# One shared seven-bank PSUM ring for scores, row-max pieces, projections and transposes in the attention phase

A Trainium2 kernel in raw Bass, reviewed for correctness before it was run.

## The reference

~~~python
import numpy as np
import jax
import jax.numpy as jnp
def _softmax(x, axis=-1):
    return jax.nn.softmax(x, axis=axis)
def _gelu(x):
    return jax.nn.gelu(x, approximate=True)
def _silu(x):
    return jax.nn.silu(x)
def _sigmoid(x):
    return jax.nn.sigmoid(x)
def _layernorm(x, axis=-1, eps=1e-05):
    m = jnp.mean(x, axis=axis, keepdims=True)
    v = jnp.var(x, axis=axis, keepdims=True)
    return (x - m) / jnp.sqrt(v + eps)
def _scatter_add(tgt, idx, src, axis=0):
    return tgt.at[idx].add(src)
def _segment_sum(src, seg, n):
    return jax.ops.segment_sum(src, seg, n)
kernel_name = 'mk_sandwich_d1_jaxref_r4_7a4c79'
def setup_inputs(seed: int=0):
    np.random.seed(seed)
    _w = jnp.asarray
    def _L0_attn_setup():
        import jax, jax.numpy as jnp
        import numpy as np
        B, N, D = (8, 256, 256)
        H = 16
        HD = D // H
        key = jax.random.key(seed)
        ks = jax.random.split(key, 5)
        s = 0.02
        return {'x': jax.random.normal(ks[0], (B, N, D), dtype=jnp.float32), 'w_attn': jax.random.normal(ks[1], (D, 3 * D), dtype=jnp.float32) * s, 'b_attn': jnp.zeros((3 * D,), dtype=jnp.float32), 'w_proj': jax.random.normal(ks[2], (D, D), dtype=jnp.float32) * s, 'b_proj': jnp.zeros((D,), dtype=jnp.float32)}
    _L0_attn_in = _L0_attn_setup()
    def _L0_ffn_setup():
        import jax, jax.numpy as jnp
        import numpy as np
        D_IN, D_HID = (256, 1024)
        def _ternary(key, shape):
            return jax.random.randint(key, shape, -1, 2).astype(jnp.float32)
        def _tlin(x, w, s):
            return jnp.einsum('bsi,oi->bso', x, w) * s
        key = jax.random.key(seed)
        ks = jax.random.split(key, 12)
        inv = lambda fan: 1.0 / np.sqrt(fan).astype(np.float32)
        return {'x': jax.random.normal(ks[0], (4, 512, D_IN), dtype=jnp.float32), 'w1_w': _ternary(ks[1], (D_HID, D_IN)), 'w1_s': jax.random.uniform(ks[2], (D_HID,), dtype=jnp.float32) * inv(D_IN), 'w2_w': _ternary(ks[3], (D_HID, D_IN)), 'w2_s': jax.random.uniform(ks[4], (D_HID,), dtype=jnp.float32) * inv(D_IN), 'h1_w': _ternary(ks[5], (D_HID, D_HID)), 'h1_s': jax.random.uniform(ks[6], (D_HID,), dtype=jnp.float32) * inv(D_HID), 'h2_w': _ternary(ks[7], (D_HID, D_HID)), 'h2_s': jax.random.uniform(ks[8], (D_HID,), dtype=jnp.float32) * inv(D_HID), 'w3_w': _ternary(ks[9], (D_IN, D_HID)), 'w3_s': jax.random.uniform(ks[10], (D_IN,), dtype=jnp.float32) * inv(D_HID)}
    _L0_ffn_in = _L0_ffn_setup()
    _d = {'L0_attn_x': _L0_attn_in['x'], 'L0_attn_w_attn': _L0_attn_in['w_attn'], 'L0_attn_b_attn': _L0_attn_in['b_attn'], 'L0_attn_w_proj': _L0_attn_in['w_proj'], 'L0_attn_b_proj': _L0_attn_in['b_proj'], 'L0_ffn_w1_w': _L0_ffn_in['w1_w'], 'L0_ffn_w1_s': _L0_ffn_in['w1_s'], 'L0_ffn_w2_w': _L0_ffn_in['w2_w'], 'L0_ffn_w2_s': _L0_ffn_in['w2_s'], 'L0_ffn_h1_w': _L0_ffn_in['h1_w'], 'L0_ffn_h1_s': _L0_ffn_in['h1_s'], 'L0_ffn_h2_w': _L0_ffn_in['h2_w'], 'L0_ffn_h2_s': _L0_ffn_in['h2_s'], 'L0_ffn_w3_w': _L0_ffn_in['w3_w'], 'L0_ffn_w3_s': _L0_ffn_in['w3_s']}
    _x0 = _d['L0_attn_x']
    _d['L0_attn_x'] = jax.random.normal(jax.random.fold_in(jax.random.key(seed), 1), (1, 4096, 256), dtype=_x0.dtype)
    del _x0
    return _d
def reference(L0_attn_x, L0_attn_w_attn, L0_attn_b_attn, L0_attn_w_proj, L0_attn_b_proj, L0_ffn_w1_w, L0_ffn_w1_s, L0_ffn_w2_w, L0_ffn_w2_s, L0_ffn_h1_w, L0_ffn_h1_s, L0_ffn_h2_w, L0_ffn_h2_s, L0_ffn_w3_w, L0_ffn_w3_s):
    def _L0_attn_ref(x, w_attn, b_attn, w_proj, b_proj):
        import jax, jax.numpy as jnp
        import numpy as np
        B, N, D = (8, 256, 256)
        H = 16
        HD = D // H
        b, n, d = x.shape
        hd = d // H
        scale = hd ** (-0.5)
        qkv = x @ w_attn + b_attn
        q, k, v = jnp.split(qkv, 3, axis=-1)
        q = q.reshape(b, n, H, hd).transpose(0, 2, 1, 3)
        k = k.reshape(b, n, H, hd).transpose(0, 2, 1, 3)
        v = v.reshape(b, n, H, hd).transpose(0, 2, 1, 3)
        logits = jnp.einsum('bhqd,bhkd->bhqk', q, k) * scale
        causal = jnp.tril(jnp.ones((n, n), dtype=bool))
        logits = jnp.where(causal[None, None, :, :], logits, -jnp.inf)
        weights = jax.nn.softmax(logits, axis=-1)
        out = jnp.einsum('bhqk,bhkd->bhqd', weights, v)
        out = out.transpose(0, 2, 1, 3).reshape(b, n, d)
        return out @ w_proj + b_proj
    def _L0_ffn_ref(x, w1_w, w1_s, w2_w, w2_s, h1_w, h1_s, h2_w, h2_s, w3_w, w3_s):
        import jax, jax.numpy as jnp
        import numpy as np
        D_IN, D_HID = (256, 1024)
        def _ternary(key, shape):
            return jax.random.randint(key, shape, -1, 2).astype(jnp.float32)
        def _tlin(x, w, s):
            return jnp.einsum('bsi,oi->bso', x, w) * s
        h = jax.nn.silu(_tlin(x, w1_w, w1_s)) * _tlin(x, w2_w, w2_s)
        h = jax.nn.gelu(_tlin(h, h1_w, h1_s), approximate=False)
        h = jax.nn.gelu(_tlin(h, h2_w, h2_s), approximate=False)
        return _tlin(h, w3_w, w3_s)
    x = L0_attn_x
    x = x + _layernorm(_L0_attn_ref(_layernorm(x, axis=-1), L0_attn_w_attn, L0_attn_b_attn, L0_attn_w_proj, L0_attn_b_proj), axis=-1)
    x = x + _layernorm(_L0_ffn_ref(_layernorm(x, axis=-1), L0_ffn_w1_w, L0_ffn_w1_s, L0_ffn_w2_w, L0_ffn_w2_s, L0_ffn_h1_w, L0_ffn_h1_s, L0_ffn_h2_w, L0_ffn_h2_s, L0_ffn_w3_w, L0_ffn_w3_s), axis=-1)
    return x
_drawn_inputs = setup_inputs
def setup_inputs(seed=0):
    import zlib
    import numpy as np
    out = dict(_drawn_inputs(seed))
    spreads = {'L0_attn_b_attn': (0.0, 0.1), 'L0_attn_b_proj': (0.0, 0.1)}
    factors = {}
    for name, (base, spread) in spreads.items():
        noise = np.random.default_rng([zlib.crc32(name.encode()), seed]).standard_normal(out[name].shape)
        drawn = base * np.exp(spread * noise) if base else spread * noise
        out[name] = jnp.asarray(drawn.astype(out[name].dtype))
    for name, factor in factors.items():
        out[name] = (out[name] * factor).astype(out[name].dtype)
    return out
~~~

## The kernel before

This version passed the check below.

Parts that the change does not touch are left out, as marked.

~~~python
from contextlib import ExitStack
import concourse.bass as bass
from concourse import mybir
F32 = mybir.dt.float32
BF = mybir.dt.bfloat16
FR = mybir.dt.float32r
I32 = mybir.dt.int32
ALU = mybir.AluOpType
ACT = mybir.ActivationFunctionType
AX = mybir.AxisListType
T = 4096
D = 256
H = 16
HD = 16
F = 1024
CW = 512
NC = T // CW
GH = 4
NG = H // GH
SLOTS = 4
PBN = 8
LSTEP = 3
ORDERS = [[0, 1, 2, 3, 4, 5, 6, 7], [6, 0, 7, 1, 5, 2, 4, 3],
          [3, 4, 2, 5, 1, 7, 0, 6], [7, 6, 5, 4, 3, 2, 1, 0]]
RATE = 1.5
LEAD = 6.0
LEAD_END = 9.0
PIECE = 1.2
STB = [0, 1, 2]
MXB = [3, 5]
OUB = 7
PAHEAD = 4
MARGIN = 3
TURN = 2
TURN_LEAD = 3.5
NEG = -1.0e30
EPS = 1e-5
KPART = [0, 0, 1]
QPART = [0, 1, 0]
ROWS = 48
UNITS = [(g, c) for g in range(NG) for c in ORDERS[g]]
NU = len(UNITS)
LENGTH = [4 * c + 4 for _, c in UNITS]
BEGIN = [sum(LENGTH[:u]) for u in range(NU + 1)]
STEPS = BEGIN[NU]
PIECES = [2 * GH * (c + 1) for _, c in UNITS]
PBEGIN = [sum(PIECES[:u]) for u in range(NU + 1)]
MASKED = [2 * sum(k >= 4 * c for _, c in UNITS[:u] for k in range(4 * c + 4)) for u in range(NU)]
ORDER = list(range(NC - 1, -1, -1))
AHEAD_CALLS, CHUNK_CALLS = 13, 7
SPLIT_FROM = 84
# ... lines 52 to 86 left out
DUE = row_max_times()
# ... lines 88 to 96 left out
ROWS_AT = rows_at()
# ... lines 98 to 152 left out
def build(nc, x, w_attn, b_attn, b_qk, w_proj, b_proj, w1t, w1_s, w2t, w2_s, h1t, h1_s, h2t, h2_s,
          w3t, w3_s, ident, out):
    scr = nc.dram_tensor("qk_parts", (2, 2 * D, T), F32, kind="Internal").ap()
    mscr = nc.dram_tensor("row_max", (NG * NC, 2, GH * CW), F32, kind="Internal").ap()
    oscr = nc.dram_tensor("attn_out", (D, T), F32, kind="Internal").ap()
    dscr = nc.dram_tensor("attn_den", (NC, H, CW), F32, kind="Internal").ap()
    rscr = nc.dram_tensor("attn_rec", (NC, H, CW), F32, kind="Internal").ap()
    h2hi = nc.dram_tensor("h2_hi", (F, F), F32, kind="Internal").ap()
    lows = {n: nc.dram_tensor(f"low_{n}", shape, F32, kind="Internal").ap()
# ... lines 162 to 164 left out
    with ctx:
        def sb(name, shape, dt=F32):
            return ctx.enter_context(nc.sbuf_tensor(name, shape, dt))
        def sem(name):
            return ctx.enter_context(nc.semaphore(name))
        base = -(-nc.sbuf_base // 32) * 32
        sb("area", [128, 18432 + 16384 + 8192 + 8704])
        def at(name, first, n, dt=F32):
            return nc.alloc_sbuf_tensor_at(name, [128, n], dt, offset=base + 4 * first)
        A0, A1, A2, A3 = 0, 18432, 18432 + 16384, 18432 + 16384 + 8192
# ... lines 175 to 178 left out
        V = at("V", A3, 8704)[:, :].rearrange("p (t h d) -> p t h d", t=T // 128, h=H)
# ... lines 180 to 207 left out
        ps = ctx.enter_context(nc.psum_tensor("ps", [128, 8, 512], F32))
        KS = ks[:, :].rearrange("p (b h t) -> p b h t", b=2, h=2)
        QS = qs[:, :].rearrange("p (s h t) -> p s h t", s=SLOTS, h=2)
        PB = pb[:, :].rearrange("p (n t) -> p n t", n=PBN)
# ... lines 212 to 218 left out
        INX = [b[0] for b in bufs]
        INT = [b[1] for b in bufs]
        TP = [b[2] for b in bufs]
        OB = tail[:, 2048:3072].rearrange("p (b t) -> p b t", b=2)
# ... lines 223 to 227 left out
        WP = tail[:, 0:512].rearrange("p (k n) -> p k n", k=2)
# ... lines 229 to 233 left out
        RD = [tail[:, 800 + 64 * i:864 + 64 * i] for i in range(2)]
        STG = [tail[:, 1024 + 512 * i:1536 + 512 * i] for i in range(2)]
        LO = wst[:, 0:512]
        HI = wst[:, 512:1024]
        XX = [late3[:, 1024 * b:1024 + 1024 * b].rearrange("p (i d) -> p i d", i=4)
              for b in range(2)]
        YY = late3[:, 2048:3072].rearrange("p (i d) -> p i d", i=4)
        OT = late3[:, 3072:4096].rearrange("p (k t) -> p k t", k=2)
        ZZ = late3[:, 3072:4096].rearrange("p (i d) -> p i d", i=4)
        BP = late3[:, 4096:4352]
        DN = tail[:, 2048:3072].rearrange("p (k t) -> p k t", k=2)
        DN0 = late3[:, 1024:2048].rearrange("p (k t) -> p k t", k=2)
        SG = [tail[:, 1024 + 512 * b:1536 + 512 * b] for b in range(2)]
        XT = [[xtr[:, 2048 * b + 1024 * i:2048 * b + 1024 * i + 1024].rearrange(
            "p (k t) -> p k t", k=2) for i in range(2)] for b in range(2)]
        HA = [har[:, 4096 * i:4096 * i + 4096].rearrange("p (k t) -> p k t", k=8) for i in range(2)]
        HB = [hbr[:, 4096 * i:4096 * i + 4096].rearrange("p (k t) -> p k t", k=8) for i in range(2)]
        WL = wlr[:, :]
# ... lines 252 to 323 left out
        NSC = 4 * STEPS
        NS = 44
# ... lines 326 to 332 left out
        def split_tiles():
            n = 0
            for name, src, res in (("w1", w1t, W1), ("w2", w2t, W2), ("h1", h1t, H1),
                                   ("h2", h2t, None), ("w3", w3t, W3)):
                K, N = src.shape
                kk, nn = max(1, 512 // N), min(512, N)
                for k in range(0, K // 128, kk):
                    for j in range(0, N, nn):
                        yield n, name, src, res, kk, slice(k, k + kk), slice(j, j + nn)
                        n += 1
        def part(a, ks, js):
            return a.rearrange("(k p) n -> p k n", p=128)[:, ks, js]
        bank_of = {}
        def tensor_program(e):
            w = Lane(e)
            ring_free = [(s_c, 5)] * len(MXB)
            taken = 0
            def take(what):
                nonlocal taken
                r = taken % len(MXB)
                taken += 1
                bank_of[what] = ps[:, MXB[r]:MXB[r] + 2, :]
                w.wait_ge(*ring_free[r])
                return r, bank_of[what]
            def turned(c):
                for _ in range(12):
                    yield
                w.wait_ge(s_id, 16)
                w.wait_ge(s_xn, 4 * c + 4)
                r, bank = take(("turn", c))
                for k in range(2):
                    for i in range(4):
                        mm_ = e.transpose(bank[:, k, 128 * i:128 * i + 128],
                                          INX[c % 2][:, i, 128 * k:128 * k + 128], idf[:, :])
                mm_.then_inc(s_tr, 1)
                ring_free[r] = (s_xt, c + 1)
                yield
            def projected(c):
                for kind, f in stages():
                    if kind == "qk":
                        w.wait_ge(s_xt, c + 1)
                        w.wait_ge(s_w, 48)
                        r, bank = take(("qk", c, f))
                        ring_free[r] = (s_hi, 4 * c + f + 1)
                        for k in range(2):
                            mm_ = e.matmul(bank[:, 0, :], wa[:, k, 128 * f:128 * f + 128],
                                           INT[c % 2][:, k, :], start=(k == 0), stop=(k == 1))
                        mm_.then_inc(s_qk, 1)
                    if kind == "v":
                        r, bank = take(("v", c, f))
                        ring_free[r] = (s_ve, 4 * c + f + 2)
                        for i in (f, f + 1):
                            for k in range(2):
                                mm_ = e.matmul(bank[:, i % 2, 0:D], INT[c % 2][:, k, 128 * i:128 * i + 128],
                                               wa[:, k, 2 * D:3 * D], start=(k == 0),
                                               stop=(k == 1))
                            mm_.then_inc(s_v, 1)
                    yield
            def pieces():
                n = 0
                for u, (g, c) in enumerate(UNITS):
                    for p in range(2):
                        for qt in range(4):
                            for k in range(c + 1):
                                wide = CW if k < c else 128 * (qt + 1)
                                w.wait_ge(s_ql[u % SLOTS], 96 * (u // SLOTS + 1))
                                w.wait_ge(s_kl[g], 96 * (k + 1))
                                r, bank = take(("piece", n))
                                for j in range(2):
                                    rows = slice(64 * j, 64 * j + ROWS)
                                    mm_ = e.matmul(
                                        bank[:, j, 0:wide],
                                        QS[rows, u % SLOTS, p, 128 * qt:128 * qt + 128],
                                        KS[rows, g % 2, p, CW * k:CW * k + wide], start=True,
                                        stop=k < c, tile_position=(64 * j, 0))
                                if k == c:
                                    w.wait_ge(s_c, 11)
                                    w.wait_ge(s_g, 5)
                                    for pick, first in ((pick_a, wide - 128), (pick_b, wide - 64)):
                                        for j in range(2):
                                            rows = slice(64 * j, 64 * j + 64)
                                            mm_ = e.matmul(
                                                bank[:, j, first:first + 64], pick[rows, :],
                                                tri[rows, :], start=False, stop=pick is pick_b,
                                                tile_position=(64 * j, 0))
                                mm_.then_inc(s_ap, 1)
                                n += 1
                                ring_free[r] = (s_mx, n)
                                if n in ROWS_AT:
                                    v = ROWS_AT[n]
                                    r, bank = take(("rows", v))
                                    w.wait_ge(s_ms, 3 * v + 1)
                                    e.transpose(bank[0:16, 0, 0:128], mm[:, :],
                                                idf[:, :]).then_inc(s_mt, 1)
                                    ring_free[r] = (s_ms, 3 * v + 3)
                                yield
            def front_a(n, take):
                yield
                yield
                for i in range(4):
                    w.wait_ge(s_on, 2 * n + 2)
                    w.wait_ge(s_wl, 96)
                    r, bank = take(("proj", n, i))
                    for k in range(2):
                        mm_ = e.matmul(bank[:, 0, 0:D], OT[:, k, 128 * i:128 * i + 128],
                                       WP[:, k, :], start=(k == 0), stop=(k == 1))
                    mm_.then_inc(s_pj, 1)
                    yield r, (s_y, 4 * n + i + 1)
            def values(step, u, kt):
                g, c = UNITS[u]
                off = 128 * max(0, kt - 4 * c)
                w.wait_ge(s_ex, 4 * step + 4)
                if kt >= 4 * c:
                    w.wait_ge(s_pm, MASKED[u] + 2 * (kt - 4 * c) + 2)
                w.wait_ge(s_oc, u)
                w.wait_ge(s_ve, 4 * (kt // 4) + 4)
                for h in range(GH):
                    mm_ = e.matmul(ps[32 * h:32 * h + HD + 1, OUB, off:CW],
                                   V[:, kt, GH * g + h, :], PB[:, (4 * step + h) % PBN, off:CW],
                                   start=(kt == 0), stop=(kt == 4 * c + 3),
                                   tile_position=(0, 32 * h))
                mm_.then_inc(s_pv, 1)
            chunks, maxima = inputs(turned, projected), pieces()
            def beat(n):
                for kind in turns[n]:
                    next(chunks if kind == "c" else maxima)
            early = iter(())
            def early_front():
                for _ in range(12 + 14):
                    yield
                for said in front_a(0, take):
                    if said:
                        ring_free[said[0]] = said[1]
                    yield
            step = 0
            late = None
            for u, (g, c) in enumerate(UNITS):
                for kt in range(LENGTH[u]):
                    beat(3 * step)
                    off = 128 * max(0, kt - 4 * c)
                    for p in range(2):
                        w.wait_ge(s_mr[u % SLOTS], 32 * (u // SLOTS + 1))
                        w.wait_ge(s_ql[u % SLOTS], 96 * (u // SLOTS + 1))
                        w.wait_ge(s_kl[g], 96 * (kt // 4 + 1))
                        n = 4 * step + 2 * p
                        for j in range(2):
                            rows = slice(64 * j, 64 * j + ROWS + 2)
                            if n + j >= len(STB):
                                w.wait_ge(s_ex, n + j + 1 - len(STB))
                            mm_ = e.matmul(ps[:, STB[(n + j) % len(STB)], off:CW],
                                           KS[rows, g % 2, p, 128 * kt:128 * kt + 128],
                                           QS[rows, u % SLOTS, p, off:CW], start=True,
                                           stop=True, tile_position=(64 * j, 0))
                            mm_.then_inc(s_sT, 1)
                        beat(3 * step + p + 1)
                    if late is not None:
                        values(*late)
                    late = (step, u, kt)
                    step += 1
                    if u == NU - 4 and kt == 0:
                        w.wait_ge(s_fl, 1)
                        r, bank = take("flag")
                        e.matmul(bank[0:1, 0, 0:1], accs[:, :], one[:, :], start=True,
                                 stop=True).then_inc(s_fl, 1)
                        ring_free[r] = (s_fl, 3)
                        early = early_front()
                    next(early, None)
                    if u > NU - 4:
                        next(early, None)
            for _ in early:
                pass
            values(*late)
            w.wait_ge(s_ex, NSC)
            w.wait_ge(s_oc, NU)
            for r in range(len(MXB)):
                w.wait_ge(*ring_free[r])
        def tensor_late(e, general):
            w = Lane(e)
            free8 = [None] * 8
            taken = 0
            lows_used = 0
            def take(what):
                nonlocal taken
                r = taken % 8
                taken += 1
                bank_of[what] = ps[:, r, :]
                if free8[r]:
                    w.wait_ge(*free8[r])
                return r, bank_of[what]
            def low(nk, wide):
                nonlocal lows_used
                lows_used += 1
                return WL[:, 0:nk * wide].rearrange("p (k n) -> p k n", k=nk)
            def front_b(n):
                for k in range(2):
                    w.wait_ge(s_yr, 4 * n + 4)
                    r, bank = take(("back", n, k))
                    for i in range(4):
                        mm_ = e.transpose(bank[:, 128 * i:128 * i + 128],
                                          YY[:, i, 128 * k:128 * k + 128], idf[:, :])
                    mm_.then_inc(s_t3, 1)
                    free8[r] = (s_c4, 2 * n + k + 1)
            def front_a(n):
                yield
                yield
                for i in range(4):
                    w.wait_ge(s_on, 2 * n + 2)
                    r, bank = take(("proj", n, i))
                    for k in range(2):
                        mm_ = e.matmul(bank[:, 0:D], OT[:, k, 128 * i:128 * i + 128], WP[:, k, :],
                                       start=(k == 0), stop=(k == 1))
                    mm_.then_inc(s_pj, 1)
                    free8[r] = (s_y, 4 * n + i + 1)
                    yield
            def product(what, W, m, src, nk, ready):
                r, bank = take(what)
                ms = slice(128 * m, 128 * m + 128)
                if general:
                    rest = low(nk, 128)
                for k in range(nk):
                    w.wait_ge(*ready(k))
                    e.matmul(bank, W[:, k, ms], src[0][:, k, :], start=(k == 0), stop=False)
                    if general:
# ... lines 556 to 558 left out
                        if k == nk - 1:
                            mm_.then_inc(s_wf, 1)
                    mm_ = e.matmul(bank, W[:, k, ms], src[1][:, k, :], start=False,
                                   stop=(k == nk - 1))
                mm_.then_inc(s_mm, 1)
                return r
            front_b(0)
            w.wait_ge(s_wl, 96)
            for n in range(NC):
# ... lines 568 to 590 left out
                for i in range(4):
                    r, bank = take(("w3", n, i))
                    isl = slice(128 * i, 128 * i + 128)
                    for k in range(8):
# ... lines 595 to 599 left out
                        if general:
# ... lines 601 to 603 left out
                            if k % 4 == 3:
                                mm_.then_inc(s_wf, 1)
                        mm_ = e.matmul(bank[:, 0:D], HA[1][:, k, isl], W3[:, k, :], start=False,
                                       stop=(k == 7))
                    mm_.then_inc(s_l4, 1)
                    free8[r] = (s_z, 4 * n + i + 1)
        def vector_program(e):
            w = Lane(e)
            norms = 0
            def norm_steps(tiles):
# ... lines 614 to 624 left out
                e.tensor_scalar(ve[:, :], mv[:, :, 0:2].rearrange("p i c -> p c i")[:, 1, :], EPS,
                                None, ALU.add).then_inc(s_vv, 1)
                yield
                yield
            e.memset(half[:, :], -0.5).then_inc(s_c, 1)
            e.memset(one[:, :], 1.0).then_inc(s_c, 1)
            e.memset(pick_a[:, :], 0.0).then_inc(s_c, 1)
            e.memset(pick_b[:, :], 0.0).then_inc(s_c, 1)
            e.memset(ps[:, OUB, :], 0.0).then_inc(s_c, 1)
            w.wait_ge(s_id, 16)
            w.wait_ge(s_c, 4)
            for f in (0, 64):
                rows = slice(f, f + 64)
                e.tensor_copy(pick_a[rows, 0:63], idf[rows, f:f + 63]).then_inc(s_c, 1)
                e.tensor_copy(pick_b[rows, 0:64], idf[rows, f + 63:f + 64].to_broadcast(
                    [64, 64])).then_inc(s_c, 1)
                e.tensor_copy(pick_b[rows, 64:127], idf[rows, f:f + 63]).then_inc(s_c, 1)
            def turned(c):
                X = INX[c % 2]
# ... lines 644 to 652 left out
            def projected(c):
                b = c % 2
                for kind, f in stages():
                    if kind == "v":
                        for i in (f, f + 1):
                            w.wait_ge(s_v, 4 * c + i + 1)
                            w.wait_ge(s_w, 48)
                            w.wait_ge(s_g, 8)
                            e.tensor_tensor(
                                V[:, 4 * c + i, :, 0:HD],
                                bank_of["v", c, f][:, i % 2, 0:D].rearrange("p (h d) -> p h d", h=H),
                                bv.rearrange("p (h d) -> p h d", h=H), ALU.add).then_inc(s_ve, 1)
                    yield
            def pieces():
                n = 0
                for u, (g, c) in enumerate(UNITS):
                    for p in range(2):
                        for qt in range(4):
                            for k in range(c + 1):
                                wide = CW if k < c else 128 * (qt + 1)
                                w.wait_ge(s_ap, n + 1)
                                e.tensor_reduce(mp[:, u % 2, 2 * p:2 * p + 2, qt, k],
                                                bank_of["piece", n][:, :, 0:wide], AX.X,
                                                ALU.max).then_inc(s_mx, 1)
                                n += 1
                                if n == PBEGIN[u + 1]:
                                    w.wait_ge(s_mx, n)
                                    if u:
                                        w.wait_ge(s_mt, u)
                                    e.tensor_reduce(mm[:, :], mp[:, u % 2, :, :, 0:c + 1], AX.X,
                                                    ALU.max).then_inc(s_ms, 1)
                                if n in ROWS_AT:
                                    row_max(ROWS_AT[n])
                                yield
            def row_max(u):
                bank = bank_of["rows", u]
                w.wait_ge(s_mt, u + 1)
                if u:
                    w.wait_ge(s_mw[(u - 1) % 2], 16 * ((u - 1) // 2 + 1))
                e.tensor_scalar(m1[:, 0, :], bank[0:16, 0, 0:128], -1.0, None,
                                ALU.mult).then_inc(s_ms, 1)
                w.wait_ge(s_ms, 3 * u + 2)
                e.scalar_tensor_tensor(out=m1[:, 1, :], in0=bank[0:16, 0, 0:128], scalar=-1.0,
                                       in1=m1[:, 0, :].bitcast(F32), op0=ALU.mult,
                                       op1=ALU.subtract).then_inc(s_ms, 1)
            def front_a(n):
                b = n % 2
                X = XX[b]
                dn = DN0 if n == 0 else DN
                for k in range(2):
                    w.wait_ge(s_in[b], 32 * (n // 2 + 1))
                    w.wait_ge(s_dr[b], 256 * (n // 2 + 1))
                    e.tensor_tensor(OT[:, k, :], OT[:, k, :], dn[:, k, :],
                                    ALU.mult).then_inc(s_on, 1)
                    yield
                for i in range(4):
                    w.wait_ge(s_pj, 4 * n + i + 1)
                    w.wait_ge(s_bp, 16)
                    if n:
                        w.wait_ge(s_t3, 2 * n)
                    bank = bank_of["proj", n, i]
                    e.tensor_tensor(YY[:, i, :], bank[:, 0, 0:D] if n == 0 else bank[:, 0:D], BP,
                                    ALU.add).then_inc(s_y, 1)
                    yield
                w.wait_ge(s_y, 4 * n + 4)
                yield from norm_steps([YY[:, i, :] for i in range(4)])
                for i in range(4):
                    w.wait_ge(s_pw, norms)
                    e.tensor_scalar(YY[:, i, :], YY[:, i, :], mv[:, i, 0:1], rstd[:, i:i + 1],
                                    ALU.subtract, ALU.mult).then_inc(s_yn, 1)
                    yield
                for i in range(4):
                    w.wait_ge(s_yn, 4 * n + 4)
                    e.tensor_tensor(X[:, i, :], X[:, i, :], YY[:, i, :], ALU.add).then_inc(s_res, 1)
                    yield
                w.wait_ge(s_res, 4 * n + 4)
# ... lines 729 to 751 left out
            for u in range(NU):
                for kt in range(LENGTH[u]):
# ... lines 754 to 756 left out
                    if u == NU - 4 and kt == 0:
                        w.wait_ge(s_wa, NS)
                        e.tensor_reduce(accs[:, :], acc[:, :], AX.X, ALU.add).then_inc(s_fl, 1)
                        w.wait_ge(s_fl, 2)
                        e.tensor_copy(flag[:, :], bank_of["flag"][0:1, 0, 0:1]).then_inc(s_fl, 1)
                        early = early_front()
                    next(early, None)
                    if u > NU - 4:
                        next(early, None)
            for _ in early:
                pass
# ... lines 768 to 777 left out
            def output(n):
                X = XX[n % 2]
# ... lines 780 to 804 left out
            for n in range(NC):
# ... lines 806 to 833 left out
                for i in range(4):
                    w.wait_ge(s_l4, 4 * n + i + 1)
                    w.wait_ge(s_pj, 4 * min(n + 2, NC))
                    e.tensor_tensor(ZZ[:, i, :], bank_of["w3", n, i][:, 0:D], S3,
                                    ALU.mult).then_inc(s_z, 1)
                behind = output(n)
            for _ in behind:
                pass
        def scalar_program(e):
            w = Lane(e)
            def turned(c):
                for _ in range(12):
                    yield
                w.wait_ge(s_tr, c + 1)
                if c >= 2:
                    w.wait_ge(s_v, 4 * (c - 2) + 4)
                e.copy(INT[c % 2], bank_of["turn", c]).then_inc(s_xt, 1)
                yield
            def projected(c):
                b = c % 2
                for kind, f in stages():
                    if kind == "qk":
                        w.wait_ge(s_qk, 4 * c + f + 1)
                        w.wait_ge(s_w, 48)
                        if c >= 2:
                            w.wait_ge(s_scr[b], 32 * (c // 2))
                        bank = bank_of["qk", c, f][:, 0, :]
                        e.activation(TP[b][:, 1, f, :].bitcast(F32), bank, ACT.Identity,
                                     bias=ba[:, f:f + 1])
                        e.activation(TP[b][:, 0, f, :], bank, ACT.Identity,
                                     bias=ba[:, f:f + 1]).then_inc(s_hi, 1)
                    yield
            def flush(u, steps):
                w.wait_ge(s_pv, steps)
                if u >= 2:
                    w.wait_ge(s_os[u % 2], os_done(u - 2))
                e.copy(OB[:, u % 2, :], ps[:, OUB, :]).then_inc(s_oc, 1)
            def split():
                for n, name, src, res, kk, ks, js in split_tiles():
# ... lines 873 to 876 left out
                    w.wait_ge(s_scr[1], 128)
                    w.wait_ge(s_v, 32)
                    if res is None and n > H2_TILES[0]:
                        w.wait_ge(s_we, 16 * (n - H2_TILES[0]))
# ... lines 881 to 896 left out
            for u, (g, c) in enumerate(UNITS):
                for kt in range(LENGTH[u]):
                    off = 128 * max(0, kt - 4 * c)
                    beat(3 * step)
                    for p in range(2):
                        for h in (2 * p, 2 * p + 1):
                            n = 4 * step + h
                            w.wait_ge(s_sT, n + 1)
                            if step >= 2:
                                w.wait_ge(s_pv, step - 1)
                            e.activation(PB[:, n % PBN, off:CW], ps[:, STB[n % len(STB)], off:CW],
                                         ACT.Exp, scale=HD ** -0.5).then_inc(s_ex, 1)
                        beat(3 * step + p + 1)
                    if kt == 0 and u:
                        flush(u - 1, step)
                    step += 1
                    if step > SPLIT_FROM and step % 2:
                        next(weights, None)
                    if u == NU - 4 and kt == 0:
                        for _ in weights:
                            pass
            flush(NU - 1, STEPS)
            def two_parts(bank, dst, n, j, m):
                e.copy(dst[0][:, m, :], bank).then_inc(s_sp, 1)
            def front_b(n):
                b = n % 2
                for k in range(2):
                    w.wait_ge(s_t3, 2 * n + k + 1)
                    if n >= 2:
                        w.wait_ge(s_mm, 32 * (n - 2) + 16)
                    e.copy(XT[b][0][:, k, :], bank_of["back", n, k]).then_inc(s_c3, 1)
            w.wait_ge(s_pv, STEPS)
            front_b(0)
# ... lines 930 to 959 left out
        def gpsimd_program(e):
# ... lines 961 to 976 left out
            for n, rows in enumerate((slice(32, 64), slice(96, 128))):
                w.wait_ge(s_g, 5 + n)
                e.memset(KS[rows, 0, :, 0:CW].bitcast(F32), 1.0).then_inc(s_g, 1)
            w.wait_ge(s_g, 7)
            e.memset(V[:, :, :, HD:HD + 1], 1.0).then_inc(s_g, 1)
            w.wait_ge(s_c, 1)
            w.wait_ge(s_g, 8)
            def turned(c):
# ... lines 985 to 988 left out
                if c == 0:
                    for n, rows in enumerate((slice(32, 64), slice(96, 128))):
                        w.wait_ge(s_g, 8 + n)
                        e.memset(KS[rows, 0, :, CW:T].bitcast(F32), 1.0).then_inc(s_g, 1)
                    w.wait_ge(s_g, 10)
                if c == 1:
                    for n, rows in enumerate((slice(32, 64), slice(96, 128))):
                        if n:
                            w.wait_ge(s_ko, n)
                        e.memset(KS[rows, 1, :, :].bitcast(F32), 1.0).then_inc(s_ko, 1)
                    w.wait_ge(s_ko, 2)
                for _ in range(7):
                    yield
            def projected(c):
                for kind, f in stages():
                    if kind == "qk":
                        w.wait_ge(s_hi, 4 * c + f + 1)
                        if c or f:
                            w.wait_ge(s_lo, 4 * c + f)
# ... lines 1008 to 1032 left out
            def masks(u, step, kt, p):
# ... lines 1034 to 1036 left out
                a = PB[:, first:first + 2, off:off + 128]
                w.wait_ge(s_ex, 4 * step + 2 * p + 2)
                if n:
                    w.wait_ge(s_pm, n)
# ... lines 1041 to 1066 left out
        def sync_program(e):
            w = Lane(e)
            def dma(dst, src):
                dst, src = (a.bitcast(F32) if a.dtype == FR else a for a in (dst, src))
                return e.dma_start(dst, src)
            dma(idf[:, :], ident).then_inc(s_id, 16)
            dma(wa, w_attn.rearrange("(k p) n -> p k n", p=128)).then_inc(s_w, 16)
            dma(ba[:, :], b_qk).then_inc(s_w, 16)
            dma(bv, b_attn[2 * D:3 * D].rearrange("(a n) -> a n", a=1)
                .to_broadcast([128, D])).then_inc(s_w, 16)
            def load_x(c):
                if c >= 2:
                    w.wait_ge(s_tr, c - 1)
                dma(INX[c % 2], x[c * CW:(c + 1) * CW, :].rearrange(
                    "(i p) d -> p i d", p=128)).then_inc(s_x[c % 2], 16)
            def load_k(g, c):
                w.wait_ge(s_scr[c % 2], 32 * (c // 2 + 1))
                if g == 0:
                    w.wait_ge(s_g, 10 if c else 7)
                if g == 1:
                    w.wait_ge(s_ko, 2)
# ... lines 1088 to 1124 left out
            def pieces():
                n = 0
                for u, (g, c) in enumerate(UNITS):
                    for _ in range(PIECES[u]):
                        n += 1
                        if n in ROWS_AT:
                            v = ROWS_AT[n]
                            s = v % SLOTS
                            w.wait_ge(s_ms, 3 * v + 3)
                            dma(mscr[v].rearrange("i (p q) -> p i q", q=128),
                                m1[:, :, :]).then_inc(s_mw[v % 2], 16)
                            w.wait_ge(s_mw[v % 2], 16 * (v // 2 + 1))
                            if v >= SLOTS:
# ... lines 1138 to 1143 left out
            def flush(u):
                g, c = UNITS[u]
                w.wait_ge(s_oc, u + 1)
                for h in range(GH):
                    dma(oscr[16 * (GH * g + h):16 * (GH * g + h) + 16, c * CW:(c + 1) * CW],
                        OB[32 * h:32 * h + 16, u % 2, :]).then_inc(s_os[u % 2], 16)
                    dma(dscr[c, GH * g + h:GH * g + h + 1, :],
                        OB[32 * h + 16:32 * h + 17, u % 2, :]).then_inc(s_os[u % 2], 16)
            def split():
                w.wait_ge(s_scr[0], 128)
                w.wait_ge(s_scr[1], 128)
                w.wait_ge(s_tr, 8)
                w.wait_ge(s_v, 32)
                dma(WP, w_proj.rearrange("(k p) n -> p k n", p=128)).then_inc(s_wl, 16)
                for dst, src in ((S1, w1_s), (S2, w2_s), (G1, h1_s), (G2, h2_s)):
# ... lines 1159 to 1184 left out
            def load_rec(n, dn):
                b, c = n % 2, ORDER[n]
                w.wait_ge(s_rs[b], 16 * (n // 2 + 1))
                for k in range(2):
                    for h in range(8):
                        dma(dn[16 * h:16 * h + 16, k, :], rscr[c, 8 * k + h:8 * k + h + 1, :]
                            .to_broadcast([16, CW])).then_inc(s_dr[b], 16)
            def load_in(n):
                b, c = n % 2, ORDER[n]
# ... lines 1194 to 1199 left out
                dma(OT, oscr.rearrange("(k p) t -> p k t", p=128)[
                    :, :, c * CW:(c + 1) * CW]).then_inc(s_in[b], 16)
                if n >= 2:
                    w.wait_ge(s_out[b], 16 * (n // 2))
# ... lines 1204 to 1228 left out
            for u, (g, c) in enumerate(UNITS):
                for kt in range(LENGTH[u]):
# ... lines 1231 to 1244 left out
                    if u == NU - 4 and kt == 0:
# ... lines 1246 to 1251 left out
                        w.wait_ge(s_wd, 16 * NS)
                        w.wait_ge(s_we, 16 * len(H2_TILES))
                        dma(H2, h2hi.rearrange("(k p) n -> p k n", p=128)).then_inc(s_h2, 16)
                        early = early_front()
# ... lines 1256 to 1262 left out
        def sync_late(e, general):
# ... lines 1264 to 1276 left out
            def before_front(n, behind):
                if n < NC:
# ... lines 1279 to 1291 left out
                    for k in range(2):
                        for h in range(8):
                            dma(DN[16 * h:16 * h + 16, k, :], rscr[c, 8 * k + h:8 * k + h + 1, :]
                                .to_broadcast([16, CW])).then_inc(s_dr[b], 16)
                for _ in behind:
                    yield
            def load_in(n):
# ... lines 1299 to 1302 left out
                dma(OT, oscr.rearrange("(k p) t -> p k t", p=128)[
                    :, :, c * CW:(c + 1) * CW]).then_inc(s_in[b], 16)
                if n >= 2:
                    w.wait_ge(s_out[b], 16 * (n // 2))
# ... lines 1307 to 1342 left out
        def late(e, program):
            e.wait_ge(s_fl, 3)
            value = e.value_load(flag[:, :].bitcast(I32))
            with e.If(value != 0):
# ... lines 1347 to 1366 left out
def kernel(**inputs):
# ... lines 1368 to 1389 left out
    args = [nc.dram_tensor(k, v.shape, mb.dt.from_np(v.dtype), kind="ExternalInput").ap()
            for k, v in arrays.items()]
    out = nc.dram_tensor("out_0", (T, D), F32, kind="ExternalOutput").ap()
# ... lines 1393 to 1396 left out
~~~

## The change

The attention phase used three fixed PSUM banks for score tiles and two two-bank slots for everything else except what `values` accumulates in bank `OUB`. The change pools banks 0 to 6 into one ring that hands out single banks in TensorE program order. Each `take` records the semaphore value that will free the bank, so score tiles can run further ahead of the exponentials. Two-bank items become two single-bank items, or share one bank's columns, and the `s_tr`, `s_xt`, `s_ap` and `s_mx` counts are rescaled to match.

~~~diff
--- before.py
+++ after.py
@@ -25,10 +25,9 @@
 RATE = 1.5
 LEAD = 6.0
 LEAD_END = 9.0
 PIECE = 1.2
-STB = [0, 1, 2]
-MXB = [3, 5]
+RING = 7
 OUB = 7
 PAHEAD = 4
 MARGIN = 3
 TURN = 2
@@ -344,47 +343,45 @@
             return a.rearrange("(k p) n -> p k n", p=128)[:, ks, js]
         bank_of = {}
         def tensor_program(e):
             w = Lane(e)
-            ring_free = [(s_c, 5)] * len(MXB)
+            ring_free = [(s_c, 5)] * RING
             taken = 0
-            def take(what):
+            def take(what, freed):
                 nonlocal taken
-                r = taken % len(MXB)
+                r = taken % RING
                 taken += 1
-                bank_of[what] = ps[:, MXB[r]:MXB[r] + 2, :]
+                bank_of[what] = ps[:, r, :]
                 w.wait_ge(*ring_free[r])
-                return r, bank_of[what]
+                ring_free[r] = freed
+                return bank_of[what]
             def turned(c):
                 for _ in range(12):
                     yield
                 w.wait_ge(s_id, 16)
                 w.wait_ge(s_xn, 4 * c + 4)
-                r, bank = take(("turn", c))
                 for k in range(2):
+                    bank = take(("turn", c, k), (s_xt, 2 * c + k + 1))
                     for i in range(4):
-                        mm_ = e.transpose(bank[:, k, 128 * i:128 * i + 128],
+                        mm_ = e.transpose(bank[:, 128 * i:128 * i + 128],
                                           INX[c % 2][:, i, 128 * k:128 * k + 128], idf[:, :])
-                mm_.then_inc(s_tr, 1)
-                ring_free[r] = (s_xt, c + 1)
+                    mm_.then_inc(s_tr, 1)
                 yield
             def projected(c):
                 for kind, f in stages():
                     if kind == "qk":
-                        w.wait_ge(s_xt, c + 1)
+                        w.wait_ge(s_xt, 2 * c + 2)
                         w.wait_ge(s_w, 48)
-                        r, bank = take(("qk", c, f))
-                        ring_free[r] = (s_hi, 4 * c + f + 1)
+                        bank = take(("qk", c, f), (s_hi, 4 * c + f + 1))
                         for k in range(2):
-                            mm_ = e.matmul(bank[:, 0, :], wa[:, k, 128 * f:128 * f + 128],
+                            mm_ = e.matmul(bank, wa[:, k, 128 * f:128 * f + 128],
                                            INT[c % 2][:, k, :], start=(k == 0), stop=(k == 1))
                         mm_.then_inc(s_qk, 1)
                     if kind == "v":
-                        r, bank = take(("v", c, f))
-                        ring_free[r] = (s_ve, 4 * c + f + 2)
+                        bank = take(("v", c, f), (s_ve, 4 * c + f + 2))
                         for i in (f, f + 1):
                             for k in range(2):
-                                mm_ = e.matmul(bank[:, i % 2, 0:D], INT[c % 2][:, k, 128 * i:128 * i + 128],
+                                mm_ = e.matmul(bank[:, D * (i % 2):D * (i % 2) + D], INT[c % 2][:, k, 128 * i:128 * i + 128],
                                                wa[:, k, 2 * D:3 * D], start=(k == 0),
                                                stop=(k == 1))
                             mm_.then_inc(s_v, 1)
                     yield
@@ -396,49 +393,51 @@
                             for k in range(c + 1):
                                 wide = CW if k < c else 128 * (qt + 1)
                                 w.wait_ge(s_ql[u % SLOTS], 96 * (u // SLOTS + 1))
                                 w.wait_ge(s_kl[g], 96 * (k + 1))
-                                r, bank = take(("piece", n))
+                                banks = [take(("piece", n, j), (s_mx, 2 * n + j + 1))
+                                         for j in range(2)]
                                 for j in range(2):
                                     rows = slice(64 * j, 64 * j + ROWS)
                                     mm_ = e.matmul(
-                                        bank[:, j, 0:wide],
+                                        banks[j][:, 0:wide],
                                         QS[rows, u % SLOTS, p, 128 * qt:128 * qt + 128],
                                         KS[rows, g % 2, p, CW * k:CW * k + wide], start=True,
                                         stop=k < c, tile_position=(64 * j, 0))
+                                    if k < c:
+                                        mm_.then_inc(s_ap, 1)
                                 if k == c:
                                     w.wait_ge(s_c, 11)
                                     w.wait_ge(s_g, 5)
                                     for pick, first in ((pick_a, wide - 128), (pick_b, wide - 64)):
                                         for j in range(2):
                                             rows = slice(64 * j, 64 * j + 64)
                                             mm_ = e.matmul(
-                                                bank[:, j, first:first + 64], pick[rows, :],
+                                                banks[j][:, first:first + 64], pick[rows, :],
                                                 tri[rows, :], start=False, stop=pick is pick_b,
                                                 tile_position=(64 * j, 0))
-                                mm_.then_inc(s_ap, 1)
+                                            if pick is pick_b:
+                                                mm_.then_inc(s_ap, 1)
                                 n += 1
-                                ring_free[r] = (s_mx, n)
                                 if n in ROWS_AT:
                                     v = ROWS_AT[n]
-                                    r, bank = take(("rows", v))
+                                    bank = take(("rows", v), (s_ms, 3 * v + 3))
                                     w.wait_ge(s_ms, 3 * v + 1)
-                                    e.transpose(bank[0:16, 0, 0:128], mm[:, :],
+                                    e.transpose(bank[0:16, 0:128], mm[:, :],
                                                 idf[:, :]).then_inc(s_mt, 1)
-                                    ring_free[r] = (s_ms, 3 * v + 3)
                                 yield
-            def front_a(n, take):
+            def front_a(n):
                 yield
                 yield
                 for i in range(4):
                     w.wait_ge(s_on, 2 * n + 2)
                     w.wait_ge(s_wl, 96)
-                    r, bank = take(("proj", n, i))
+                    bank = take(("proj", n, i), (s_y, 4 * n + i + 1))
                     for k in range(2):
-                        mm_ = e.matmul(bank[:, 0, 0:D], OT[:, k, 128 * i:128 * i + 128],
+                        mm_ = e.matmul(bank[:, 0:D], OT[:, k, 128 * i:128 * i + 128],
                                        WP[:, k, :], start=(k == 0), stop=(k == 1))
                     mm_.then_inc(s_pj, 1)
-                    yield r, (s_y, 4 * n + i + 1)
+                    yield
             def values(step, u, kt):
                 g, c = UNITS[u]
                 off = 128 * max(0, kt - 4 * c)
                 w.wait_ge(s_ex, 4 * step + 4)
@@ -459,12 +458,9 @@
             early = iter(())
             def early_front():
                 for _ in range(12 + 14):
                     yield
-                for said in front_a(0, take):
-                    if said:
-                        ring_free[said[0]] = said[1]
-                    yield
+                yield from front_a(0)
             step = 0
             late = None
             for u, (g, c) in enumerate(UNITS):
                 for kt in range(LENGTH[u]):
@@ -474,13 +470,12 @@
                         w.wait_ge(s_mr[u % SLOTS], 32 * (u // SLOTS + 1))
                         w.wait_ge(s_ql[u % SLOTS], 96 * (u // SLOTS + 1))
                         w.wait_ge(s_kl[g], 96 * (kt // 4 + 1))
                         n = 4 * step + 2 * p
+                        banks = [take(("score", n + j), (s_ex, n + j + 1)) for j in range(2)]
                         for j in range(2):
                             rows = slice(64 * j, 64 * j + ROWS + 2)
-                            if n + j >= len(STB):
-                                w.wait_ge(s_ex, n + j + 1 - len(STB))
-                            mm_ = e.matmul(ps[:, STB[(n + j) % len(STB)], off:CW],
+                            mm_ = e.matmul(banks[j][:, off:CW],
                                            KS[rows, g % 2, p, 128 * kt:128 * kt + 128],
                                            QS[rows, u % SLOTS, p, off:CW], start=True,
                                            stop=True, tile_position=(64 * j, 0))
                             mm_.then_inc(s_sT, 1)
@@ -490,12 +485,11 @@
                     late = (step, u, kt)
                     step += 1
                     if u == NU - 4 and kt == 0:
                         w.wait_ge(s_fl, 1)
-                        r, bank = take("flag")
-                        e.matmul(bank[0:1, 0, 0:1], accs[:, :], one[:, :], start=True,
+                        bank = take("flag", (s_fl, 3))
+                        e.matmul(bank[0:1, 0:1], accs[:, :], one[:, :], start=True,
                                  stop=True).then_inc(s_fl, 1)
-                        ring_free[r] = (s_fl, 3)
                         early = early_front()
                     next(early, None)
                     if u > NU - 4:
                         next(early, None)
@@ -503,9 +497,9 @@
                 pass
             values(*late)
             w.wait_ge(s_ex, NSC)
             w.wait_ge(s_oc, NU)
-            for r in range(len(MXB)):
+            for r in range(RING):
                 w.wait_ge(*ring_free[r])
         def tensor_late(e, general):
             w = Lane(e)
             free8 = [None] * 8
@@ -654,14 +648,14 @@
                 b = c % 2
                 for kind, f in stages():
                     if kind == "v":
                         for i in (f, f + 1):
-                            w.wait_ge(s_v, 4 * c + i + 1)
+                            w.wait_ge(s_v, 4 * c + f + 2)
                             w.wait_ge(s_w, 48)
                             w.wait_ge(s_g, 8)
                             e.tensor_tensor(
                                 V[:, 4 * c + i, :, 0:HD],
-                                bank_of["v", c, f][:, i % 2, 0:D].rearrange("p (h d) -> p h d", h=H),
+                                bank_of["v", c, f][:, D * (i % 2):D * (i % 2) + D].rearrange("p (h d) -> p h d", h=H),
                                 bv.rearrange("p (h d) -> p h d", h=H), ALU.add).then_inc(s_ve, 1)
                     yield
             def pieces():
                 n = 0
@@ -669,15 +663,16 @@
                     for p in range(2):
                         for qt in range(4):
                             for k in range(c + 1):
                                 wide = CW if k < c else 128 * (qt + 1)
-                                w.wait_ge(s_ap, n + 1)
-                                e.tensor_reduce(mp[:, u % 2, 2 * p:2 * p + 2, qt, k],
-                                                bank_of["piece", n][:, :, 0:wide], AX.X,
-                                                ALU.max).then_inc(s_mx, 1)
+                                for j in range(2):
+                                    w.wait_ge(s_ap, 2 * n + j + 1)
+                                    e.tensor_reduce(mp[:, u % 2, 2 * p + j, qt, k:k + 1],
+                                                    bank_of["piece", n, j][:, 0:wide], AX.X,
+                                                    ALU.max).then_inc(s_mx, 1)
                                 n += 1
                                 if n == PBEGIN[u + 1]:
-                                    w.wait_ge(s_mx, n)
+                                    w.wait_ge(s_mx, 2 * n)
                                     if u:
                                         w.wait_ge(s_mt, u)
                                     e.tensor_reduce(mm[:, :], mp[:, u % 2, :, :, 0:c + 1], AX.X,
                                                     ALU.max).then_inc(s_ms, 1)
@@ -688,12 +683,12 @@
                 bank = bank_of["rows", u]
                 w.wait_ge(s_mt, u + 1)
                 if u:
                     w.wait_ge(s_mw[(u - 1) % 2], 16 * ((u - 1) // 2 + 1))
-                e.tensor_scalar(m1[:, 0, :], bank[0:16, 0, 0:128], -1.0, None,
+                e.tensor_scalar(m1[:, 0, :], bank[0:16, 0:128], -1.0, None,
                                 ALU.mult).then_inc(s_ms, 1)
                 w.wait_ge(s_ms, 3 * u + 2)
-                e.scalar_tensor_tensor(out=m1[:, 1, :], in0=bank[0:16, 0, 0:128], scalar=-1.0,
+                e.scalar_tensor_tensor(out=m1[:, 1, :], in0=bank[0:16, 0:128], scalar=-1.0,
                                        in1=m1[:, 0, :].bitcast(F32), op0=ALU.mult,
                                        op1=ALU.subtract).then_inc(s_ms, 1)
             def front_a(n):
                 b = n % 2
@@ -710,9 +705,9 @@
                     w.wait_ge(s_bp, 16)
                     if n:
                         w.wait_ge(s_t3, 2 * n)
                     bank = bank_of["proj", n, i]
-                    e.tensor_tensor(YY[:, i, :], bank[:, 0, 0:D] if n == 0 else bank[:, 0:D], BP,
+                    e.tensor_tensor(YY[:, i, :], bank[:, 0:D], BP,
                                     ALU.add).then_inc(s_y, 1)
                     yield
                 w.wait_ge(s_y, 4 * n + 4)
                 yield from norm_steps([YY[:, i, :] for i in range(4)])
@@ -757,9 +752,9 @@
                     if u == NU - 4 and kt == 0:
                         w.wait_ge(s_wa, NS)
                         e.tensor_reduce(accs[:, :], acc[:, :], AX.X, ALU.add).then_inc(s_fl, 1)
                         w.wait_ge(s_fl, 2)
-                        e.tensor_copy(flag[:, :], bank_of["flag"][0:1, 0, 0:1]).then_inc(s_fl, 1)
+                        e.tensor_copy(flag[:, :], bank_of["flag"][0:1, 0:1]).then_inc(s_fl, 1)
                         early = early_front()
                     next(early, None)
                     if u > NU - 4:
                         next(early, None)
@@ -843,12 +838,13 @@
             w = Lane(e)
             def turned(c):
                 for _ in range(12):
                     yield
-                w.wait_ge(s_tr, c + 1)
-                if c >= 2:
-                    w.wait_ge(s_v, 4 * (c - 2) + 4)
-                e.copy(INT[c % 2], bank_of["turn", c]).then_inc(s_xt, 1)
+                for k in range(2):
+                    w.wait_ge(s_tr, 2 * c + k + 1)
+                    if c >= 2:
+                        w.wait_ge(s_v, 4 * (c - 2) + 4)
+                    e.copy(INT[c % 2][:, k, :], bank_of["turn", c, k]).then_inc(s_xt, 1)
                 yield
             def projected(c):
                 b = c % 2
                 for kind, f in stages():
@@ -856,9 +852,9 @@
                         w.wait_ge(s_qk, 4 * c + f + 1)
                         w.wait_ge(s_w, 48)
                         if c >= 2:
                             w.wait_ge(s_scr[b], 32 * (c // 2))
-                        bank = bank_of["qk", c, f][:, 0, :]
+                        bank = bank_of["qk", c, f]
                         e.activation(TP[b][:, 1, f, :].bitcast(F32), bank, ACT.Identity,
                                      bias=ba[:, f:f + 1])
                         e.activation(TP[b][:, 0, f, :], bank, ACT.Identity,
                                      bias=ba[:, f:f + 1]).then_inc(s_hi, 1)
@@ -903,9 +899,9 @@
                             n = 4 * step + h
                             w.wait_ge(s_sT, n + 1)
                             if step >= 2:
                                 w.wait_ge(s_pv, step - 1)
-                            e.activation(PB[:, n % PBN, off:CW], ps[:, STB[n % len(STB)], off:CW],
+                            e.activation(PB[:, n % PBN, off:CW], bank_of["score", n][:, off:CW],
                                          ACT.Exp, scale=HD ** -0.5).then_inc(s_ex, 1)
                         beat(3 * step + p + 1)
                     if kt == 0 and u:
                         flush(u - 1, step)
@@ -1075,9 +1071,9 @@
             dma(bv, b_attn[2 * D:3 * D].rearrange("(a n) -> a n", a=1)
                 .to_broadcast([128, D])).then_inc(s_w, 16)
             def load_x(c):
                 if c >= 2:
-                    w.wait_ge(s_tr, c - 1)
+                    w.wait_ge(s_tr, 2 * (c - 1))
                 dma(INX[c % 2], x[c * CW:(c + 1) * CW, :].rearrange(
                     "(i p) d -> p i d", p=128)).then_inc(s_x[c % 2], 16)
             def load_k(g, c):
                 w.wait_ge(s_scr[c % 2], 32 * (c // 2 + 1))
@@ -1151,9 +1147,9 @@
                         OB[32 * h + 16:32 * h + 17, u % 2, :]).then_inc(s_os[u % 2], 16)
             def split():
                 w.wait_ge(s_scr[0], 128)
                 w.wait_ge(s_scr[1], 128)
-                w.wait_ge(s_tr, 8)
+                w.wait_ge(s_tr, 16)
                 w.wait_ge(s_v, 32)
                 dma(WP, w_proj.rearrange("(k p) n -> p k n", p=128)).then_inc(s_wl, 16)
                 for dst, src in ((S1, w1_s), (S2, w2_s), (G1, h1_s), (G2, h2_s)):
                     dma(dst, src).then_inc(s_wl, 16)
~~~

## The check

The check is the build for the chip, then a run in the instruction-level simulator with its race detector on. The run must end, and the outputs must be finite and agree with the reference within bounds. The ways it can end:

A. it passes
B. a data race: two accesses to the same memory (SBUF, PSUM or DRAM) that nothing orders, a PSUM bank conflict among them
C. a semaphore race: a wait that different increments can meet, or an increment or clear that is not ordered with a wait and can change what the wait sees
D. deadlock or hang: instructions wait on each other for ever, whether the build finds the cycle, the simulator stops, or the run times out
E. NaN or inf turns up in an output or on the way
F. wrong values: finite, but they differ from the reference by more than the check allows
G. a read of memory that was never written or still holds another tile's data, or an access out of bounds
H. the build refuses the kernel: no space, an operand or instruction that the hardware rules do not allow, or a check of the builder such as low-precision accumulation
I. the chip stops the program with an error

## The review, before the run

**Ring mechanics.** `take` waits on `ring_free[r]`, then stores the new owner's release, so take k waits for the consumer of take k-7. Banks 0..6 never meet `OUB = 7`. The first lap waits `(s_c, 5)`, which the vector memsets reach with no dependence on TensorE.

**Releases, owner by owner.**
- Score n: released by `s_ex >= n+1`. The exp of n reads `bank_of["score", n]` and makes exactly that increment. Safe.
- Turn (c,k): `s_xt >= 2c+k+1`, with one scalar copy per k. Safe.
- qk: `s_hi >= 4c+f+1`, raised by the second of the two in-order activations. Unchanged.
- v: `s_ve >= 4c+f+2`, after both vector adds. Safe.
- Piece (n,j): `s_mx >= 2n+j+1`, one reduce per bank. Safe.
- Rows: `s_ms >= 3v+3`. proj: `s_y >= i+1`. flag: `s_fl >= 3`. Each is the last read of its bank.

**Rescaled counts.**
- `s_tr` gains two per chunk. `load_x(c)` needs chunk c-2 finished, which is 2(c-2)+2 = `2 * (c - 1)`. The sync `split` needs 8 chunks, so 16. Both were changed.
- `s_xt`: the qk stage waits `2 * c + 2`, so both halves of INT are present. The v stage follows qk on the same engine.
- `s_ap`: for `k < c` each main matmul increments. On the diagonal only the two `pick_b` matmuls do, in order j=0 then j=1. Both cases give two per piece, and vector waits `2 * n + j + 1`. There are 1152 pieces, so the count ends at 2304, the same as `NSC`.
- `mm` waits `s_mx >= 2 * n` before reducing `mp`. Correct.

**Two v results in one bank.** Columns 0:256 and 256:512 now share a bank. The second group's `start` clears written bits over the whole bank, but not data, and the first group has already stopped. This agrees with the Trainium skill's PSUM page. The remaining danger is vector reading half 0 while TensorE writes half 1. The wait `s_v >= 4 * c + f + 2` for both i closes it.

**Bank collisions.** The j=0 and j=1 row tiles always get consecutive, different banks. Vector reads piece bank 0 only after its last matmul, while TensorE may still write bank 1. A bank passing from scalar to vector goes through a TensorE write that waited for the first reader.

**Deadlock.** Scores can now wait on vector, which they never did before.
- All engines follow the same `turns`, and each consumer handles an item at the position where TensorE produces it. A wait on take k-7 therefore points backwards in the common order.
- Exps of a step wait `s_pv >= step - 1`, supplied at the end of the previous TensorE step.
- `flush(u-1, step)` waits for `values(step-1)`, which TensorE issues after this step's scores and beats. Scalar has by then passed this step's exps and beats, so TensorE can reach it.
- Vector's `row_max(u)` waits for the DMA of row u-1, issued earlier.
- A step averages two pieces, so about eight takes. Seven banks look back about one step, close to the former two-slot lag for pieces.
- In the early front, proj i and its YY add should share an index. With two `next(early)` per step and no pieces, proj 3 waits for proj 0. Before, proj 2 did, so this is looser.

**Shapes.** `mp[..., k:k+1]` against `[128, wide]` has the same form as the existing `accs`/`acc` reduce. The copy into `INT[c % 2][:, k, :]` is [128,512] on both sides. `yield from front_a(0)` keeps the old six yields.

**End of phase.** TensorE waits for all `RING` releases plus `s_oc >= NU`, so `tensor_late` starts with eight free banks.

**Numerics.** The products and maxima are the same; only placement changes.

**Least trust.** The merged ring's dependence of scores on vector deserves the least trust, especially around units 28 to 31, where last pieces and the early front overlap. Vector's and sync's `early_front` bodies are not shown. Unshown lines could also still use `STB`, `MXB` or an old count, though every visible use was converted.

Chances: A 0.83, B 0.04, C 0.01, D 0.06, E 0.01, F 0.02, G 0.01, H 0.02, I 0.00.

Forecast: A

## The result

The version passed the check. It also gave the right result on a Trainium2 chip.

## Why

It held because each new single-bank owner has a release that its last reader alone can meet, and because every count that the split doubled was rescaled wherever it shows. Nothing was run with a part left out, so the slips named below are not run.

**The ring.** `take` does `w.wait_ge(*ring_free[r])` and then `ring_free[r] = freed`, so take k waits for the consumer of take k-7. Scores are released by `(s_ex, n + j + 1)`, and the exp of score n + j is the instruction that makes that increment. Piece banks are released by `(s_mx, 2 * n + j + 1)`, one reduce per bank. Each reader touches only columns that its own matmuls wrote: `off:CW` for scores, `0:wide` for pieces, `bank[0:16, 0:128]` for row maxima. What an earlier kind of owner left in the bank is therefore never read.

**Two v results in one bank.** This is the sharpest change. Before, `i % 2` picked a bank; now it picks columns `D * (i % 2)` onward. The Trainium skill's page "PSUM — Partial Sum Buffer" says that a first matmul clears accumulate bits over the whole bank but no data, so finished half 0 survives the start of half 1. The same page says that a matmul writing a bank and quadrant while VectorE reads it is a collision even at disjoint columns. The wait changed from `4 * c + i + 1` to `4 * c + f + 2`, so no half is read until both are written. Keeping the old wait would have let vector read half 0 while TensorE wrote half 1.

**Piece counts.** Off the diagonal each main matmul increments `s_ap`. On the diagonal only the two `pick_b` matmuls do, j=0 before j=1. Both paths give two increments, and vector waits `2 * n + j + 1`. Incrementing after the main matmul on the diagonal too would have made four, and vector's wait could have passed before the mask was added.

**Transpose counts.** `s_tr` now rises by two per chunk. `load_x(2)` waits for 2, so both halves of chunk 0 have left `INX[0]`. The old count of 1 would have allowed the load during the second half's transposes. `s_xt` is awaited at `2 * c + 2`; the old `c + 1` would have passed chunk 0 with half of `INT` written. The sync `split` wait went from 8 to 16.

**No cycle.** In code order, scalar does a step's exps and beats, then `flush(u - 1, step)`. TensorE does the same step's scores and beats, then `values(*late)` for the step before. The flush waits for those values, and the ring releases that TensorE needs to reach them come from scalar and vector at earlier points of that order. The two takes of a pair are one place apart, so neither can wait for its partner.

**The early front.** Unit 28 has c = 3 and 16 steps with one call of `early` each; unit 29 makes two per step. The first 28 calls are spent on yields. Calls 29 and 30 issue projections 0 and 1 in one step of unit 29, and calls 31 and 32 issue 2 and 3 in the next. If no piece falls between, projection 3 waits for projection 0, and the next step's first score waits for projection 1. Vector's adds raise `s_y` for both.

**Not settled.** `turns`, `stages()` and the `early_front` bodies of vector and sync are left out, so the full interleaving behind the no-cycle argument rests on the pass. Nothing printed shows whether the ring made the kernel faster.

## On a chip

A simulator pass leaves open what real timing does to shared banks: the skill's PSUM page says the hardware does not arbitrate a bank collision: the run completes with an error status, and colliding readers mostly get wrong data. The chip run reported here gave the right result, which speaks for the widened `s_v` wait and the ring's releases. No timing on the chip is shown.

## The review in hindsight

The forecast of A was right. The deciding step was the owner-by-owner list of releases together with the rescaled counts. The key point beside it was "vector reading half 0 while TensorE writes half 1", closed by the changed `s_v` wait. The early-front remark that "proj 3 waits for proj 0" also survives a count: calls 29 to 32 of `early` fall in unit 29, two per step.

One statement is too strong: "Scores can now wait on vector, which they never did before." In the version before, a piece's `take` already waited on `s_mx` in TensorE's program, and the scores behind it in that order waited too. What is new is that a score's own wait can name a vector semaphore. This does not affect the conclusion.

The no-cycle argument leaned on "All engines follow the same `turns`", which the visible `beat` calls on TensorE and scalar support. The rest lies in lines left out, and the review named vector's and sync's `early_front` among them.

## What to carry to other kernels

When separate PSUM slots become one ring, list every owner with its last reader and the increment that reader makes, then check that a wait on take k minus the ring size always points backwards in the order all engines share. When two results move into one bank on the same partitions, check that a reader on another engine is ordered against every write to that bank, not only against the writes to its own columns; here that meant waiting for the last write. When one increment becomes two, search for every wait on that semaphore, including those on engines that only reuse a buffer, and check that each branch still makes the same number of increments.
